# A change to a kernel

A Trainium2 kernel in Tile. Each change is traced through the code before it is run; then its result is given, and at the end why.

## The inputs

From the reference program:

~~~python
kernel_name = 'mk_gnn_ffn_d2_gnn_r32_6ed72a'
~~~

The reference program's inputs, by name, type and shape:

~~~text
x: float32 [3125, 256]
src: int32 [50000]
dst: int32 [50000]
edge_attr_3: float32 [50000, 3]
edge_type_64: int32 [50000]
L0_gnn_query_emb: float32 [256]
L0_gnn_Wq: float32 [256, 256]
L0_gnn_bq: float32 [256]
L0_gnn_Wk: float32 [256, 256]
L0_gnn_bk: float32 [256]
L0_gnn_Wv: float32 [256, 256]
L0_gnn_bv: float32 [256]
L0_gnn_rel_w: float32 [64, 64]
L0_gnn_Wo: float32 [256, 256]
L0_gnn_bo: float32 [256]
L0_gnn_gamma: float32 [256]
L0_gnn_beta: float32 [256]
L0_ffn_attention_mask: float32 [8, 1, 1, 128]
L0_ffn_wr: float32 [256, 1]
L0_ffn_br: float32 [1]
L0_ffn_w1: float32 [256, 1024]
L0_ffn_b1: float32 [1024]
L0_ffn_w2: float32 [1024, 256]
L0_ffn_b2: float32 [256]
L1_gnn_lin_src_w0: float32 [64, 64]
L1_gnn_lin_src_w1: float32 [64, 64]
L1_gnn_lin_dst_w0: float32 [64, 64]
L1_gnn_lin_dst_w1: float32 [64, 64]
L1_gnn_tp1_w00: float32 [64, 64]
L1_gnn_tp1_w11: float32 [64, 64]
L1_gnn_tp1_w01: float32 [64, 64]
L1_gnn_tp1_w10: float32 [64, 64]
L1_gnn_tp2_w00: float32 [64, 64]
L1_gnn_tp2_w11: float32 [64, 64]
L1_gnn_tp2_w01: float32 [64, 64]
L1_gnn_tp2_w10: float32 [64, 64]
L1_gnn_lin_hidden_w0: float32 [64, 64]
L1_gnn_lin_hidden_w1: float32 [64, 64]
L1_gnn_lin_scalar_w: float32 [64, 64]
L1_ffn_Wr: float32 [256, 8]
L1_ffn_W1s: float32 [256, 1024]
L1_ffn_b1s: float32 [1024]
L1_ffn_W2s: float32 [1024, 256]
L1_ffn_b2s: float32 [256]
L1_ffn_W1p: float32 [8, 256, 1024]
L1_ffn_b1p: float32 [8, 1024]
L1_ffn_W2p: float32 [8, 1024, 256]
L1_ffn_b2p: float32 [8, 256]
~~~

## The kernel

This version passes the check below. Parts that the changes do not touch are left out, as marked.

~~~python
import math
from contextlib import ExitStack
import numpy as np
import concourse.bass as bass
import concourse.tile as tile
from concourse import mybir
F32 = mybir.dt.float32
F32R = mybir.dt.float32r
BF = mybir.dt.bfloat16
I32 = mybir.dt.int32
AF = mybir.ActivationFunctionType
OP = mybir.AluOpType
AX = mybir.AxisListType
PSUM = bass.MemoryType.PSUM
DRAM = bass.MemoryType.DRAM
N, D, E = 3125, 256, 50000
NT = (N + 127) // 128
NPAD = NT * 128
LAST = N - (NT - 1) * 128
NS = 392
NG = NS // 4
NB = 8
NBAT = (NG + NB - 1) // NB
BIG = 3.0e38
PADV = 1 << 20
EPS = 1e-5
NSL, NST = 32, 28
def dap(a, off, ap):
    return bass.AP(tensor=a.tensor, offset=a.offset + off, ap=ap)
class Kern:
    def __init__(self, tc, a, out):
        self.tc, self.nc, self.a, self.out = tc, tc.nc, a, out
    def pool(self, name, bufs=1, space=None, ctx=None, side=None):
# ... lines 34 to 39 stand in the diff
        c = self.cp = self.pool("consts")
        self.dp = self.pool("dram", space=DRAM)
        ji = c.tile([128, 128], I32, name="ji")
        nc.gpsimd.iota(ji, pattern=[[1, 128]], base=0, channel_multiplier=-1)
        self.idf = c.tile([128, 128], F32, name="idf")
        nc.vector.tensor_scalar(self.idf, ji, 0.0, None, op0=OP.is_equal)
        self.idb = c.tile([128, 128], BF, name="idb")
        nc.vector.tensor_copy(self.idb, self.idf)
        self.iof = c.tile([128, 128], F32, name="iof")
        nc.gpsimd.iota(self.iof, pattern=[[1, 128]], base=0, channel_multiplier=0,
                       allow_small_or_imprecise_dtypes=True)
        self.iop = c.tile([128, 1], F32, name="iop")
        nc.gpsimd.iota(self.iop, pattern=[[1, 1]], base=0, channel_multiplier=1,
                       allow_small_or_imprecise_dtypes=True)
# ... lines 54 to 59 left out
        self.ones = c.tile([128, 128], F32, name="ones")
        nc.vector.memset(self.ones, 1.0)
    def split(self, pool, src, shape, name, bufs=None, lo_engine=None):
        nc = self.nc
        kw = {} if bufs is None else {"bufs": bufs}
        hi = pool.tile(shape, F32R, name=name + "h", **kw)
        lo = pool.tile(shape, F32R, name=name + "l", **kw)
        nc.scalar.copy(hi, src)
        (lo_engine or nc.vector).tensor_tensor(lo, src, hi.bitcast(F32), op=OP.subtract)
        return hi, lo
    def mm3(self, out, lh, ll, rh, rl, start, stop):
        nc = self.nc
# ... lines 72 to 91 stand in the diff
                nc.scalar.activation(y[:, t, :], x[:, t, :], AF.Identity, bias=mb[:, i:i + 1], scale=rs[:, i:i + 1])
            else:
                nc.vector.tensor_scalar(y[:, t, :], x[:, t, :], rs[:, i:i + 1], mb[:, i:i + 1],
                                        op0=OP.mult, op1=OP.add)
    def meta(self):
        nc, a, dp = self.nc, self.a, self.dp
        cp = self.mp = self.pool("metac")
        src, dst, typ, att = a["src"], a["dst"], a["edge_type_64"], a["edge_attr_3"]
        self.srcT = cp.tile([128, NS], I32, name="srcT")
# ... lines 101 to 105 left out
        self.sh = cp.tile([128, NS, 3], F32, name="sh")
# ... lines 107 to 117 left out
            def rows(dest, ap, w, wid, base=0):
                for j in range(3):
                    lo = 1 if (base < 0 and j == 0) else 0
                    nc.sync.dma_start(dest[lo:128, j, 0:wid], dap(ap, w * (128 * (128 * j + lo) + base),
                                                                 [[128 * w, 128 - lo], [1, wid]]))
                if base < 0:
                    nc.sync.dma_start(dest[0:1, 0, w:wid], dap(ap, 0, [[wid, 1], [1, wid - w]]))
                nc.sync.dma_start(dest[0:6, 3, 0:wid], dap(ap, w * (128 * 384 + base), [[128 * w, 6], [1, wid]]))
                k = w * (E - 128 * 390 - base)
                nc.sync.dma_start(dest[6:7, 3, 0:k], dap(ap, w * (128 * 390 + base), [[k, 1], [1, k]]))
# ... lines 128 to 166 left out
            dg = p.tile([128, 4, 128], F32, name="dg")
# ... lines 168 to 176 left out
                    pt = ps.tile([128, 128], F32, name="pt", tag="ps")
# ... lines 178 to 210 left out
            po = ps.tile([128, NG], F32, name="po", tag="ps")
# ... lines 212 to 249 left out
        nc, a, cp, dp = self.nc, self.a, self.cp, self.dp
        self.qtab = dp.tile([NPAD + 128, 256], F32, name="qtab")
        self.kvtab = dp.tile([NPAD, 512], F32, name="kvtab")
        self.nfd = dp.tile([NPAD, 256], F32, name="nfd")
# ... lines 254 to 258 left out
            nf = p.tile([128, NT, 256], F32, name="nf0")
# ... lines 260 to 292 left out
                    pt = ps.tile([128, 2, 128], F32, name="pt")
# ... lines 294 to 302 left out
                    kv = w.tile([128, 512], F32, name="kv")
# ... lines 304 to 308 left out
    def gnn0(self):
        nc, a, tc = self.nc, self.a, self.tc
        self.agg0 = self.dp.tile([N + 128, 264], F32, name="agg0")
        PF = 3
        with ExitStack() as ctx:
# ... lines 314 to 335 left out
            DG, TY, QW, KV, OT, OY, QE, RE, SC, EX, US, CV, PN, OH = ({} for _ in range(14))
# ... lines 337 to 372 left out
                    SC[b] = w2.tile([128, 4, 32], F32, name="sc")
# ... lines 374 to 406 left out
            def msteps(b):
# ... lines 408 to 440 left out
                scan(ff, PN[b][:, 0], st, CV[b][:, 0:1], False)
                scan(fb, PN[b][:, 1], st, CV[b][:, 1:2], True)
                nc.vector.tensor_tensor(ff, ff, fb, op=OP.max)
                nc.vector.tensor_tensor(ff, st, ff, op=OP.subtract)
                nc.scalar.activation(fb, ff, AF.Exp)
                ex = mi[:, 128:256]
                nc.tensor.transpose(ex, fb, self.idf)
# ... lines 448 to 472 stand in the diff
                PA[g] = pa
            def evac(g):
                AB[g] = w2.tile([128, 260], F32, name="ab")
                nc.scalar.copy(AB[g], PA.pop(g))
            def comb(g):
                b, i = divmod(g, NB)
                pu = PU[g] = p1.tile([128, 260], F32, name="pu")
                nc.tensor.matmul(pu, lhsT=TG.pop(g), rhs=AB.pop(g), start=True, stop=True)
                if g and i:
                    nc.tensor.matmul(pu[0:1, :], lhsT=self.oc[:, g:g + 1], rhs=US[g - 1], start=False, stop=True,
                                     skip_group_check=True)
                elif g:
# ... lines 485 to 493 stand in the diff
                rv = nc.sync.value_load(self.bg[0:1, g:g + 1], min_val=0, max_val=N)
                nc.sync.dma_start(self.agg0[bass.ds(rv, 128), 0:260], US[g])
            AB, PA = {}, {}
# ... lines 497 to 499 left out
            def pump():
                if mq and next(mq[0], mq) is mq:
                    mq.pop(0)
# ... lines 503 to 539 left out
    def tile_rows(self, t):
        return LAST if t == NT - 1 else 128
    def ffn_weights(self, p, w1, w2, name, stage, bufs=None):
        nc = self.nc
        kw = {} if bufs is None else {"bufs": bufs}
        res = []
        for nm, src, shape, pat in (("1", w1, [128, 2, 1024], "(c p) f -> p c f"),
                                    ("2", w2, [128, 8, 256], "(c p) f -> p c f")):
            f = stage.tile(shape, F32, name=name + nm + "f", tag="stage")
            nc.sync.dma_start(f, src.rearrange(pat, p=128))
            hi = p.tile(shape, F32R, name=name + nm + "h", **kw)
            lo = p.tile(shape, F32R, name=name + nm + "l", **kw)
            nc.scalar.copy(hi, f)
            nc.vector.tensor_tensor(lo, f, hi.bitcast(F32), op=OP.subtract)
            if nm == "1":
                res.append([lambda c, s, t=t: t[:, c, s] for t in (hi, lo)])
            else:
                res.append([lambda f, t=t: t[:, f, :] for t in (hi, lo)])
        return res
    def xsplit(self, w, ps, tiles, name):
        nc = self.nc
        n = 128 * len(tiles)
        pt = ps.tile([128, 2, 256], F32, name="pt")
        for i, xt in enumerate(tiles):
            for c in range(2):
                nc.tensor.transpose(pt[:, c, 128 * i:128 * i + 128], xt[:, 128 * c:128 * c + 128], self.idf)
        hi = w.tile([128, 2, 256], F32R, name=name + "h")
        lo = w.tile([128, 2, 256], F32R, name=name + "l")
        nc.scalar.copy(hi[:, :, 0:n], pt[:, :, 0:n])
        nc.vector.tensor_tensor(lo[:, :, 0:n], pt[:, :, 0:n], hi[:, :, 0:n].bitcast(F32), op=OP.subtract)
        return hi, lo, n
    def ffn(self, w, ph, py, xh, xl, n, w1, w2, b1, act, emit, bias=None):
        nc = self.nc
        hs = []
        for f2 in range(4):
            p = ph.tile([128, 2, 256], F32, name="ph")
            for k in range(2):
                f = 2 * f2 + k
                for c in range(2):
                    s = slice(128 * f, 128 * f + 128)
                    self.mm3(p[:, k, 0:n], w1[0](c, s), w1[1](c, s), xh[:, c, 0:n], xl[:, c, 0:n],
                             c == 0, c == 1)
            h = w.tile([128, 2, 256], F32, name="h")
# ... lines 583 to 590 stand in the diff
        y = py.tile([128, 2, 256], F32, name="py")
        for i in range(n // 128):
            if bias is not None:
                nc.tensor.matmul(y[:, i, :], lhsT=bias[0][i], rhs=bias[1], start=True, stop=False)
            for f in range(8):
                s = slice(128 * i, 128 * i + 128)
                hh, hl = hs[f // 2]
                self.mm3(y[:, i, :], hh[:, f % 2, s], hl[:, f % 2, s], w2[0](f), w2[1](f),
                         f == 0 and bias is None, f == 7)
            emit(i, y[:, i, :])
    def bcast(self, p, ap, n, name, eng=None):
# ... lines 602 to 743 stand in the diff
        self.ru = gp.tile([128, 128], F32, name="ru")
# ... lines 745 to 826 stand in the diff
        PF = 3
        with ExitStack() as ctx:
            ftp = self.pool("g1ft", bufs=PF + 4, ctx=ctx)
            w2 = self.pool("g1w2", bufs=2, ctx=ctx)
            w3 = self.pool("g1w3", bufs=3, ctx=ctx)
            pp = self.pool("g1pp", bufs=1, space=PSUM, ctx=ctx)
            FT, XT, HT, EO, G3, OR, OC_, AB, TG, US, PA, PU = ({} for _ in range(12))
# ... lines 834 to 839 left out
            def dots(g):
                sh = self.sh[:, 4 * g:4 * g + 4, :, None].to_broadcast([128, 4, 3, 64])
# ... lines 842 to 863 left out
                nm = w3.tile([128, 4], F32, name="nm")
# ... lines 865 to 895 left out
                pa = PA[g] = pp.tile([128, 256], F32, name="pa")
# ... lines 897 to 915 left out
                pu = PU[g] = pp.tile([128, 256], F32, name="pu")
# ... lines 917 to 978 left out
            pt = ps.tile([128, 2, 256], F32, name="pt")
# ... lines 980 to 988 left out
                    f = stg.tile([128, 1024], F32, name="stg")
# ... lines 990 to 1006 left out
                    ag = w.tile([128, 256], F32, name="ag", bufs=3)
# ... lines 1008 to 1014 left out
                    pl = ps.tile([128, 2, 256], F32, name="py")
# ... lines 1016 to 1025 left out
            cd = p.tile([128, 8, NT], F32, name="cd")
# ... lines 1027 to 1056 left out
            tri = p.tile([128, 128], F32, name="tri")
            nc.vector.tensor_scalar(tri, self.iof, self.iop, None, op0=OP.is_gt)
            fl = lambda x: x.rearrange("p e t -> p (e t)")
            pr = ps.tile([128, 2, 256], F32, name="pt")
# ... lines 1061 to 1110 left out
                pm = ps.tile([128, 2, 256], F32, name="pt")
# ... lines 1112 to 1127 left out
                def emit(i, y):
                    nc.vector.tensor_copy(yt[:, i, :], y)
                    if i:
                        nc.scalar.dma_start(self.ybuf[256 * s:256 * s + 256].rearrange("(i p) d -> p i d", p=128), yt)
# ... lines 1132 to 1164 left out
        nv = nc.values_load(self.badi, min_val=0, max_val=1 << 20)
# ... lines 1166 to 1217 left out
    def general0(self):
        nc, a = self.nc, self.a
        def body(p, ps, off, n, gather, across, eq, old):
# ... lines 1221 to 1230 left out
            sc = p.tile([128, 4], F32, name="gsc")
# ... lines 1232 to 1236 left out
            for h in range(4):
                nc.vector.tensor_tensor(t, msk, across(sc[:, h:h + 1]), op=OP.add)
                nc.vector.tensor_reduce(mx[:, h:h + 1], t, axis=AX.X, op=OP.max)
            new = p.tile([128, 264], F32, name="gnew")
            nc.vector.tensor_tensor(new[:, 260:264], mx, old[:, 260:264], op=OP.max)
            s1 = p.tile([128, 4], F32, name="gs1")
            nc.vector.tensor_tensor(s1, old[:, 260:264], new[:, 260:264], op=OP.subtract)
# ... lines 1244 to 1258 stand in the diff
    def general1(self):
        nc, a = self.nc, self.a
        def body(p, ps, off, n, gather, across, eq, old):
            ft = p.tile([128, 576], F32, name="gft")
            gather(ft[:, 0:512], self.ftab, 0)
# ... lines 1264 to 1315 left out
            pa = ps.tile([128, 256], F32, name="gpa1")
# ... lines 1317 to 1320 left out
    def body(self):
        ET = mybir.EngineType
        tc = self.tc
        with ExitStack() as outer:
            self.ctx = outer
            self.consts()
            with ExitStack() as ctx:
                self.ctx = ctx
                self.meta()
                self.qkv()
                with tc.manual_schedule(engines={ET.SP, ET.Pool}):
                    self.gnn0()
# ... lines 1333 to 1339 stand in the diff
                self.general1()
            self.ctx = outer
            self.moe()
NAMES = ["x", "src", "dst", "edge_attr_3", "edge_type_64"] + ["L0_gnn_" + k for k in (
    "query_emb", "Wq", "bq", "Wk", "bk", "Wv", "bv", "rel_w", "Wo", "bo", "gamma", "beta")] + [
    "L0_ffn_" + k for k in ("wr", "br", "w1", "b1", "w2", "b2")] + ["L1_gnn_" + k for k in (
    "lin_src_w0", "lin_src_w1", "tp1_w00", "tp1_w11", "tp1_w01", "tp1_w10", "tp2_w00", "tp2_w11", "tp2_w01",
    "tp2_w10", "lin_hidden_w0", "lin_hidden_w1", "lin_scalar_w")] + ["L1_ffn_" + k for k in (
# ... lines 1348 to 1362 left out
~~~

## The check

Each version is built for the chip and then run in the instruction-level simulator with its race detector on. The run must end, and the outputs must be finite and agree with the reference within bounds. A version can fail by a data race, a semaphore race, a deadlock, NaN or inf, wrong values, a read of memory that it has not written, or a refusal by the build. The simulator fills memory that was never written with NaN and refuses most reads of bytes that still belong to an earlier tile. Tile gives a tile its slot at its first write; tiles of one tag take their slots in the order in which the code first writes them, while other ready work may be reordered; a deadlock over slots is found when the kernel is built. The race detector takes semaphore waits and drains, with what follows from them, as order. Queue order serves between TensorE's matmuls and transposes, except in the row-tile case below; on another engine it does not order a compute instruction's write after an earlier compute instruction's read, whatever the distance. It also counts as data races, when nothing orders them, two engines on one PSUM bank and 32-partition quadrant, reads included; two matmuls from different row tiles of one tiling mode into one bank and quadrant; and two Pool instructions in which different Q7 cores both read or both write the same 16 partitions, the cores being counted from each operand's start partition. A wait on an engine's compute instruction covers its earlier compute instructions. Most reads of SBUF or PSUM bytes last written under another tensor's name are refused, padding included.

## Change 1, to the kernel above

~~~diff
--- before.py
+++ after.py
@@ -34,6 +34,8 @@
         kw = {} if space is None else {"space": space}
         if side is not None:
             kw["side"] = side
+        if space != DRAM:
+            kw["reuse_waits"] = "tile"
         return (ctx or self.ctx).enter_context(self.tc.tile_pool(name=name, bufs=bufs, **kw))
     def consts(self):
         nc = self.nc
@@ -72,20 +74,37 @@
         nc.tensor.matmul(out, lhsT=lh, rhs=rh, start=start, stop=False)
         nc.tensor.matmul(out, lhsT=lh, rhs=rl, start=False, stop=False)
         nc.tensor.matmul(out, lhsT=ll, rhs=rh, start=False, stop=stop)
+    def rsqrt(self, pool, v, n, nm):
+        nc = self.nc
+        i = pool.tile([128, n], I32, name=nm + "ri")
+        nc.vector.tensor_scalar(i, v.bitcast(I32), 1, None, op0=OP.arith_shift_right)
+        nc.vector.tensor_scalar(i, i, -1.0, float(0x5F3759DF), op0=OP.mult, op1=OP.add)
+        y = i.bitcast(F32)
+        t = pool.tile([128, n], F32, name=nm + "rt")
+        for _ in range(3):
+            nc.vector.scalar_tensor_tensor(t, y, -0.5, y, op0=OP.mult, op1=OP.mult)
+            nc.vector.tensor_tensor(t, t, v, op=OP.mult)
+            nc.vector.scalar_tensor_tensor(y, t, 1.5, y, op0=OP.add, op1=OP.mult)
+        return y
+    def stats(self, pool, tiles, nm):
+        nc = self.nc
+        n = len(tiles)
+        mv = pool.tile([128, n, 2], F32, name=nm + "mv")
+        for i, x in enumerate(tiles):
+            st = pool.tile([128, 6], F32, name=nm + "st", bufs=4)
+            nc.vector.bn_stats(st, x)
+            nc.vector.bn_aggr(mv[:, i, :], st)
+        v = pool.tile([128, n], F32, name=nm + "v")
+        nc.vector.tensor_scalar(v, mv[:, :, 1], EPS, None, op0=OP.add)
+        return mv[:, :, 0], self.rsqrt(pool, v, n, nm)
+    def shift(self, pool, mean, rs, nm):
+        mb = pool.tile([128, mean.shape[-1]], F32, name=nm + "mb")
+        self.nc.vector.scalar_tensor_tensor(mb, mean, -1.0, rs, op0=OP.mult, op1=OP.mult)
+        return mb
     def layernorm(self, pool, x, y, t0, t1, nm):
         nc = self.nc
-        n = t1 - t0
-        mv = pool.tile([128, n, 2], F32, name=nm + "mv")
-        for t in range(t0, t1):
-            st = pool.tile([128, 6], F32, name=nm + "st", bufs=4)
-            nc.vector.bn_stats(st, x[:, t, :])
-            nc.vector.bn_aggr(mv[:, t - t0, :], st)
-        rs = pool.tile([128, n], F32, name=nm + "rs")
-        nc.vector.tensor_scalar(rs, mv[:, :, 1], EPS, None, op0=OP.add)
-        nc.scalar.activation(rs, rs, AF.Sqrt)
-        nc.vector.reciprocal(rs, rs)
-        mb = pool.tile([128, n], F32, name=nm + "mb")
-        nc.vector.scalar_tensor_tensor(mb, mv[:, :, 0], -1.0, rs, op0=OP.mult, op1=OP.mult)
+        mean, rs = self.stats(pool, [x[:, t, :] for t in range(t0, t1)], nm)
+        mb = self.shift(pool, mean, rs, nm)
         for t in range(t0, t1):
             i = t - t0
             if t % 2:
@@ -448,25 +467,22 @@
                 yield
                 EX[b] = w3.tile([128, 4, 32], F32, name="ex")
                 nc.scalar.copy(fl(EX[b]), ex)
-            VE, TG, PU = {}, {}, {}
+            TG, PU = {}, {}
             def vex(g, half):
                 b, i = divmod(g, NB)
                 if half == 0:
-                    VE[g] = w2.tile([128, 4, 4, 65], F32, name="ve")
-                    nc.vector.tensor_copy(VE[g][:, :, :, 64],
+                    nc.vector.tensor_copy(KV[g][:, :, 252:256],
                                           EX[b][:, :, 4 * i:4 * i + 4].rearrange("p h s -> p s h"))
-                ve = VE[g]
                 for s in (2 * half, 2 * half + 1):
                     for h in range(4):
-                        nc.scalar.activation(ve[:, s, h, 0:64], KV[g][:, s, 256 + 64 * h:320 + 64 * h], AF.Copy,
-                                             scale=EX[b][:, h, 4 * i + s:4 * i + s + 1])
+                        v = KV[g][:, s, 256 + 64 * h:320 + 64 * h]
+                        nc.scalar.activation(v, v, AF.Copy, scale=EX[b][:, h, 4 * i + s:4 * i + s + 1])
             def aggr(g):
                 b, i = divmod(g, NB)
-                ve = VE.pop(g)
                 pa = p1.tile([128, 260], F32, name="pa")
                 for s in range(4):
                     nc.tensor.matmul(pa[32 * s:32 * s + 32, :], lhsT=OH[b][:, 4 * i + s, :],
-                                     rhs=ve[:, s].rearrange("p h d -> p (h d)"), start=True, stop=True,
+                                     rhs=KV[g][:, s, 252:512], start=True, stop=True,
                                      tile_position=(0, 32 * s))
                 TG[g] = w3.tile([128, 128], F32, name="tg")
                 nc.vector.tensor_scalar(TG[g], self.iof, self.valc[:, g:g + 1], None, op0=OP.is_equal)
@@ -485,9 +501,9 @@
                     of = w2.tile([128, 4], F32, name="of")
                     nc.vector.tensor_scalar(of, CV[b][:, 2:6], self.oc[:, g:g + 1], None, op0=OP.mult)
                     for h in range(4):
-                        nc.tensor.matmul(pu[0:1, 65 * h:65 * h + 65], lhsT=of[:, h:h + 1],
-                                         rhs=US[g - 1][:, 65 * h:65 * h + 65], start=False, stop=True,
-                                         skip_group_check=True)
+                        for sl in (slice(h, h + 1), slice(4 + 64 * h, 68 + 64 * h)):
+                            nc.tensor.matmul(pu[0:1, sl], lhsT=of[:, h:h + 1], rhs=US[g - 1][:, sl], start=False,
+                                             stop=True, skip_group_check=True)
             def fin(g):
                 US[g] = w3.tile([128, 260], F32, name="us")
                 nc.scalar.copy(US[g], PU.pop(g))
@@ -583,8 +599,8 @@
             for k in range(2):
                 f = 2 * f2 + k
                 nc.scalar.activation(h[:, k, 0:n], p[:, k, 0:n], act, bias=b1[:, f:f + 1])
-            hh = w.tile([128, 2, 256], F32R, name="hh", bufs=6)
-            hl = w.tile([128, 2, 256], F32R, name="hl", bufs=6)
+            hh = w.tile([128, 2, 256], F32R, name="hh", bufs=5)
+            hl = w.tile([128, 2, 256], F32R, name="hl", bufs=5)
             nc.scalar.copy(hh[:, :, 0:n], h[:, :, 0:n])
             nc.vector.tensor_tensor(hl[:, :, 0:n], h[:, :, 0:n], hh[:, :, 0:n].bitcast(F32), op=OP.subtract)
             hs.append((hh, hl))
@@ -602,142 +618,205 @@
         t = p.tile([128, n], F32, name=name)
         (eng or self.nc.sync).dma_start(t, dap(ap, 0, [[0, 128], [1, n]]))
         return t
-    def colload(self, p, ap, k, name):
+    def colload(self, p, ap, k, name, eng=None):
         t = p.tile([128, k], F32, name=name)
-        self.nc.sync.dma_start(t, dap(ap, 0, [[1, 128], [128, k]]))
+        (eng or self.nc.sync).dma_start(t, dap(ap, 0, [[1, 128], [128, k]]))
         return t
     def mid(self):
         nc, a, cp, dp = self.nc, self.a, self.cp, self.dp
         KK = 1561
         x2 = self.x2
+        self.ftab = dp.tile([NPAD, 512], F32, name="ftab")
         with ExitStack() as ctx:
             p = self.pool("mid", ctx=ctx)
             w = self.pool("midw", bufs=2, ctx=ctx)
-            stg = self.pool("mids", ctx=ctx)
             ps = self.pool("midp", bufs=2, space=PSUM, ctx=ctx)
-            wof = stg.tile([128, 2, 256], F32, name="wof", tag="stage")
-            nc.sync.dma_start(wof, a["L0_gnn_Wo"].rearrange("(c p) f -> p c f", p=128))
-            woh, wol = self.split(p, wof, [128, 2, 256], "wo")
-            w1, w2 = self.ffn_weights(p, a["L0_ffn_w1"], a["L0_ffn_w2"], "f0", stg)
-            b1 = self.colload(p, a["L0_ffn_b1"], 8, "b1")
-            b2 = self.bcast(p, a["L0_ffn_b2"], 256, "b2")
-            bo = self.bcast(p, a["L0_gnn_bo"], 256, "bo")
-            gam = self.bcast(p, a["L0_gnn_gamma"], 256, "gam")
-            bet = self.bcast(p, a["L0_gnn_beta"], 256, "bet")
-            wr = self.bcast(p, a["L0_ffn_wr"], 256, "wr")
-            br = self.bcast(p, a["L0_ffn_br"], 1, "br")
+            with ExitStack() as c2:
+                stg = self.pool("mids", ctx=c2)
+                wof = stg.tile([128, 2, 256], F32, name="wof")
+                nc.sync.dma_start(wof, a["L0_gnn_Wo"].rearrange("(c p) f -> p c f", p=128))
+                woh, wol = self.split(p, wof, [128, 2, 256], "wo")
+                w1, w2 = self.ffn_weights(p, a["L0_ffn_w1"], a["L0_ffn_w2"], "f0", stg)
+                wxh, wxl = self.g1weights(p, stg, ps)
+            q = nc.scalar
+            b1 = self.colload(p, a["L0_ffn_b1"], 8, "b1", q)
+            b2 = self.bcast(p, a["L0_ffn_b2"], 256, "b2", q)
+            bo = self.bcast(p, a["L0_gnn_bo"], 256, "bo", q)
+            gam = self.bcast(p, a["L0_gnn_gamma"], 256, "gam", q)
+            bet = self.bcast(p, a["L0_gnn_beta"], 256, "bet", q)
+            wr = self.bcast(p, a["L0_ffn_wr"], 256, "wr", q)
+            br = self.bcast(p, a["L0_ffn_br"], 1, "br", q)
             xu = p.tile([128, NT, 256], F32, name="xu")
-            r = x2
             wv = p.tile([128, NT], F32, name="wv")
             CH = 5
-            for t0 in range(0, NT, CH):
-                for t in range(t0, t0 + CH):
-                    rows = self.tile_rows(t)
-                    ag = w.tile([128, 4, 65], F32, name="ag", bufs=3)
-                    v = w.tile([128, 256], F32, name="v", bufs=3)
-                    nf = w.tile([128, 256], F32, name="nf", bufs=3)
-                    if rows < 128:
-                        nc.gpsimd.memset(ag, 0.0)
-                    nc.sync.dma_start(ag[:rows].rearrange("p h d -> p (h d)"), self.agg0[128 * t:128 * t + rows, 0:260])
-                    nc.sync.dma_start(v, self.kvtab[128 * t:128 * t + 128, 256:512])
-                    nc.sync.dma_start(nf, self.nfd[128 * t:128 * t + 128, :])
-                    no = w.tile([128, 4], F32, name="no", bufs=3)
-                    rd = w.tile([128, 4], F32, name="rd", bufs=3)
-                    nc.vector.tensor_scalar(no, ag[:, :, 64], 0.0, None, op0=OP.is_equal)
-                    nc.vector.tensor_tensor(rd, ag[:, :, 64], no, op=OP.add)
-                    nc.vector.reciprocal(rd, rd)
-                    m = w.tile([128, 256], F32, name="m", bufs=3)
-                    nc.vector.tensor_tensor(m.rearrange("p (h d) -> p h d", h=4), ag[:, :, 0:64],
-                                            rd[:, :, None].to_broadcast([128, 4, 64]), op=OP.mult)
-                    nc.vector.scalar_tensor_tensor(m, v, no[:, 0:1], m, op0=OP.mult, op1=OP.add)
-                    mh, ml, _ = self.xsplit(w, ps, [m], "m")
-                    po = ps.tile([128, 2, 256], F32, name="po")
-                    for c in range(2):
-                        self.mm3(po[:, 0, :], mh[:, c, 0:128], ml[:, c, 0:128], woh[:, c, :], wol[:, c, :],
-                                 c == 0, c == 1)
-                    nc.gpsimd.tensor_tensor(nf, nf, bo, op=OP.add)
-                    nc.vector.tensor_tensor(r[:, t, :], po[:, 0, :], nf, op=OP.add)
-                self.layernorm(w, r, r, t0, t0 + CH, "lnr")
-                for t in range(t0, t0 + CH):
-                    rows = self.tile_rows(t)
-                    x = w.tile([128, 256], F32, name="xin", bufs=3)
-                    if rows < 128:
-                        nc.gpsimd.memset(x, 0.0)
-                    nc.sync.dma_start(x[:rows], a["x"][128 * t:128 * t + rows, :])
-                    nc.gpsimd.tensor_tensor(x, x, bet, op=OP.add)
-                    nc.vector.tensor_tensor(r[:, t, :], r[:, t, :], gam, op=OP.mult)
-                    nc.vector.tensor_tensor(r[:, t, :], r[:, t, :], x, op=OP.add)
-                self.layernorm(w, r, xu, t0, t0 + CH, "lnu")
-                for t in range(t0, t0 + CH):
+            def front(t0):
+                ld = {}
+                for n_ in ("ag", "v", "nf", "x"):
+                    ld[n_] = w.tile([128, CH, 260 if n_ == "ag" else 256], F32, name=n_,
+                                    bufs=1 if n_ in ("v", "nf") else 2)
+                rows = lambda ap: ap.rearrange("(t p) d -> p t d", p=128)
+                full = CH if t0 + CH < NT else CH - 1
+                r0, r1 = 128 * t0, 128 * (t0 + full)
+                for n_, ap in (("ag", self.agg0[:, 0:260]), ("x", a["x"])):
+                    if full < CH:
+                        nc.gpsimd.memset(ld[n_][:, full, :], 0.0)
+                        nc.sync.dma_start(ld[n_][:LAST, full, :], ap[r1:N])
+                    nc.sync.dma_start(ld[n_][:, 0:full, :], rows(ap[r0:r1]))
+                nc.sync.dma_start(ld["v"], rows(self.kvtab[r0:r0 + 128 * CH, 256:512]))
+                nc.sync.dma_start(ld["nf"], rows(self.nfd[r0:r0 + 128 * CH, :]))
+                den, m = ld["ag"][:, :, 0:4], ld["ag"][:, :, 4:260]
+                no = w.tile([128, CH, 4], F32, name="no")
+                rd = w.tile([128, CH, 4], F32, name="rd")
+                nc.vector.tensor_scalar(no, den, 0.0, None, op0=OP.is_equal)
+                nc.vector.tensor_tensor(rd, den, no, op=OP.add)
+                nc.vector.reciprocal(rd, rd)
+                for i in range(CH):
+                    nc.scalar.activation(ld["v"][:, i, :], ld["v"][:, i, :], AF.Copy, scale=no[:, i, 0:1])
+                m4 = m.rearrange("p t (h d) -> p t h d", h=4)
+                nc.vector.tensor_tensor(m4, m4, rd[:, :, :, None].to_broadcast([128, CH, 4, 64]), op=OP.mult)
+                nc.gpsimd.tensor_tensor(m, m, ld["v"], op=OP.add)
+                nc.gpsimd.tensor_tensor(ld["nf"], ld["nf"], bo[:, None, :].to_broadcast([128, CH, 256]), op=OP.add)
+                nc.gpsimd.tensor_tensor(ld["x"], ld["x"], bet[:, None, :].to_broadcast([128, CH, 256]), op=OP.add)
+                for i0 in range(0, CH, 2):
+                    k = min(2, CH - i0)
+                    mh, ml, _ = self.xsplit(w, ps, [m[:, i0 + j, :] for j in range(k)], "x")
+                    po = ps.tile([128, 2, 256], F32, name="po", bufs=1)
+                    for j in range(k):
+                        s = slice(128 * j, 128 * j + 128)
+                        for c in range(2):
+                            self.mm3(po[:, j, :], mh[:, c, s], ml[:, c, s], woh[:, c, :], wol[:, c, :],
+                                     c == 0, c == 1)
+                    nc.vector.tensor_tensor(x2[:, t0 + i0:t0 + i0 + k, :], po[:, 0:k, :], ld["nf"][:, i0:i0 + k, :],
+                                            op=OP.add)
+                T = range(t0, t0 + CH)
+                mean, rs = self.stats(w, [x2[:, t, :] for t in T], "s1")
+                nm = w.tile([128, CH], F32, name="nm")
+                nc.vector.tensor_scalar(nm, mean, -1.0, None, op0=OP.mult)
+                for i, t in enumerate(T):
+                    nc.vector.scalar_tensor_tensor(x2[:, t, :], x2[:, t, :], nm[:, i:i + 1], gam,
+                                                   op0=OP.add, op1=OP.mult)
+                    nc.vector.scalar_tensor_tensor(x2[:, t, :], x2[:, t, :], rs[:, i:i + 1], ld["x"][:, i, :],
+                                                   op0=OP.mult, op1=OP.add)
+                mean, rs = self.stats(w, [x2[:, t, :] for t in T], "s2")
+                mb = self.shift(w, mean, rs, "s2")
+                for i, t in enumerate(T):
+                    nc.scalar.activation(xu[:, t, :], x2[:, t, :], AF.Identity, bias=mb[:, i:i + 1],
+                                         scale=rs[:, i:i + 1])
                     j = w.tile([128, 256], F32, name="junk")
                     nc.vector.scalar_tensor_tensor(j, xu[:, t, :], 1.0, wr, op0=OP.mult, op1=OP.mult,
                                                    accum_out=wv[:, t:t + 1])
-            nc.vector.tensor_scalar(wv, wv, br, None, op0=OP.add)
-            wk = p.tile([128, NT], F32, name="wk")
-            pad = p.tile([128, 1], F32, name="pad")
-            nc.vector.tensor_scalar(pad, self.iop, LAST - 0.5, -BIG, op0=OP.is_gt, op1=OP.mult)
-            nc.vector.tensor_copy(wk, wv)
-            nc.vector.tensor_tensor(wk[:, NT - 1:NT], wk[:, NT - 1:NT], pad, op=OP.add)
-            wb = p.tile([128, NT, 128], F32, name="wb")
-            for t0 in range(0, NT, 4):
-                n = min(4, NT - t0)
-                pt = ps.tile([128, 4, 128], F32, name="pt")
-                for k in range(n):
-                    nc.tensor.transpose(pt[:, k, :], wk[:, t0 + k:t0 + k + 1].to_broadcast([128, 128]), self.idf)
-                nc.scalar.copy(wb[:, t0:t0 + n, :], pt[:, 0:n, :])
-            cnt = p.tile([128, NT], F32, name="cnt")
-            for t in range(NT):
-                j = w.tile([128, NT * 128], BF, name="junkb", bufs=1)
-                nc.vector.tensor_scalar(j, wb.rearrange("p t q -> p (t q)"), wk[:, t:t + 1], 0.0, op0=OP.is_gt,
-                                        op1=OP.add, accum_out=cnt[:, t:t + 1])
-            cand = p.tile([128, NT], F32, name="cand")
-            nc.vector.tensor_scalar(cand, cnt, KK - 0.5, None, op0=OP.is_lt)
-            cc = p.tile([128, NT], F32, name="cc")
-            nc.vector.tensor_scalar(cc, cnt, 1.0, None, op0=OP.add)
-            nc.vector.tensor_tensor(cc, cc, cand, op=OP.mult)
-            c1 = p.tile([128, 1], F32, name="c1")
-            nc.vector.tensor_reduce(c1, cc, axis=AX.X, op=OP.max)
-            pt = ps.tile([128, 4, 128], F32, name="pt")
-            nc.tensor.transpose(pt[:, 0, :], c1.to_broadcast([128, 128]), self.idf)
-            am = p.tile([128, 1], F32, name="am")
-            nc.vector.tensor_reduce(am, pt[:, 0, :], axis=AX.X, op=OP.max)
-            eq = p.tile([128, NT], F32, name="eq")
-            nc.vector.tensor_scalar(eq, cc, am, None, op0=OP.is_equal)
-            tri = p.tile([128, 128], F32, name="tri")
-            nc.vector.tensor_scalar(tri, self.iof, self.iop, None, op0=OP.is_gt)
-            pp = ps.tile([128, 4, 128], F32, name="pt")
-            nc.tensor.matmul(pp[:, 0, 0:NT], lhsT=tri, rhs=eq, start=True, stop=True)
-            nc.tensor.matmul(pp[:, 1, 0:NT], lhsT=self.ones, rhs=eq, start=True, stop=True)
-            ex = p.tile([128, NT + 1], F32, name="exs")
-            zz = p.tile([128, NT], F32, name="zz")
-            nc.vector.memset(ex, 0.0)
-            nc.vector.memset(zz, 1.0)
-            nc.vector.tensor_tensor_scan(ex[:, 1:], zz, pp[:, 1, 0:NT], 0.0, op0=OP.mult, op1=OP.add)
-            pos = p.tile([128, NT], F32, name="pos")
-            nc.vector.tensor_tensor(pos, pp[:, 0, 0:NT], ex[:, 0:NT], op=OP.add)
-            lim = p.tile([128, 1], F32, name="lim")
-            nc.vector.tensor_scalar(lim, am, -1.0, KK + 1.0 - 0.5, op0=OP.mult, op1=OP.add)
-            nc.vector.tensor_scalar(pos, pos, lim, None, op0=OP.is_lt)
-            nc.vector.tensor_tensor(pos, pos, eq, op=OP.mult)
-            sel = p.tile([128, NT], F32, name="sel")
-            nc.vector.tensor_scalar(sel, cc, am, None, op0=OP.is_lt)
-            nc.vector.tensor_tensor(sel, sel, cand, op=OP.mult)
-            nc.vector.tensor_tensor(sel, sel, pos, op=OP.add)
-            nc.vector.tensor_tensor(sel, sel, wv, op=OP.mult)
-            for t0 in range(0, NT, 2):
+                    nc.gpsimd.tensor_tensor(x2[:, t, :], x2[:, t, :], xu[:, t, :], op=OP.add)
+            def ffn0(t0):
                 ts = [t for t in (t0, t0 + 1) if t < NT]
-                xh, xl, n = self.xsplit(w, ps, [xu[:, t, :] for t in ts], "m")
-                def emit(i, y, ts=ts):
-                    t = ts[i]
-                    yb = w.tile([128, 256], F32, name="yb")
-                    nc.vector.tensor_tensor(yb, y, b2, op=OP.add)
-                    nc.gpsimd.tensor_tensor(xu[:, t, :], xu[:, t, :], x2[:, t, :], op=OP.add)
-                    nc.vector.scalar_tensor_tensor(x2[:, t, :], yb, sel[:, t:t + 1], xu[:, t, :],
+                xh, xl, n = self.xsplit(w, ps, [xu[:, t, :] for t in ts], "x")
+                def emit(i, y):
+                    nc.vector.tensor_tensor(xu[:, ts[i], :], y, b2, op=OP.add)
+                self.ffn(w, ps, ps, xh, xl, n, w1, w2, b1, AF.Gelu_apprx_tanh, emit)
+            def topk():
+                nc.vector.tensor_scalar(wv, wv, br, None, op0=OP.add)
+                wk = p.tile([128, NT], F32, name="wk")
+                pad = p.tile([128, 1], F32, name="pad")
+                nc.vector.tensor_scalar(pad, self.iop, LAST - 0.5, -BIG, op0=OP.is_gt, op1=OP.mult)
+                nc.vector.tensor_copy(wk, wv)
+                nc.vector.tensor_tensor(wk[:, NT - 1:NT], wk[:, NT - 1:NT], pad, op=OP.add)
+                wb = p.tile([128, NT, 128], F32, name="wb")
+                for t0 in range(0, NT, 4):
+                    n = min(4, NT - t0)
+                    pt = ps.tile([128, 4, 128], F32, name="pt")
+                    for k in range(n):
+                        nc.tensor.transpose(pt[:, k, :], wk[:, t0 + k:t0 + k + 1].to_broadcast([128, 128]), self.idf)
+                    nc.scalar.copy(wb[:, t0:t0 + n, :], pt[:, 0:n, :])
+                pi = p.tile([128, 1], I32, name="tpi")
+                nc.vector.tensor_copy(pi, self.iop)
+                pre = p.tile([128, 1], I32, name="tpre")
+                nc.vector.memset(pre, 0)
+                cd = p.tile([128, 1], I32, name="tcd")
+                tm = p.tile([128, 1], I32, name="ttm")
+                ct = p.tile([128, 1], F32, name="tct")
+                dg = p.tile([128, 1], I32, name="tdg")
+                junk = p.tile([128, NT * 128], BF, name="junkb")
+                def to_float(o, key):
+                    nc.vector.tensor_scalar(o, key, 31, None, op0=OP.arith_shift_right)
+                    nc.vector.tensor_scalar(o, o, 0, None, op0=OP.bitwise_not)
+                    nc.vector.tensor_scalar(o, o, -2147483648, None, op0=OP.bitwise_or)
+                    nc.vector.tensor_tensor(o, o, key, op=OP.bitwise_xor)
+                for sh, dig in ((25, 128), (18, 128), (11, 128), (4, 128), (0, 16)):
+                    nc.vector.tensor_scalar(cd, pi, sh, None, op0=OP.logical_shift_left)
+                    nc.vector.tensor_tensor(cd, cd, pre, op=OP.bitwise_or)
+                    to_float(tm, cd)
+                    nc.vector.tensor_scalar(junk, wb.rearrange("p t q -> p (t q)"), tm.bitcast(F32), 0.0, op0=OP.is_ge,
+                                            op1=OP.add, accum_out=ct)
+                    nc.vector.tensor_scalar(ct, ct, KK - 0.5, None, op0=OP.is_gt)
+                    nc.vector.memset(ct[0:1, :], 0.0)
+                    pt = ps.tile([128, 4, 128], F32, name="pt")
+                    nc.tensor.matmul(pt[:, 0, 0:1], lhsT=self.ones[0:dig, :], rhs=ct[0:dig, :], start=True, stop=True)
+                    nc.vector.tensor_copy(dg, pt[:, 0, 0:1])
+                    nc.vector.tensor_scalar(dg, dg, sh, None, op0=OP.logical_shift_left)
+                    nc.vector.tensor_tensor(pre, pre, dg, op=OP.bitwise_or)
+                to_float(tm, pre)
+                thr = tm.bitcast(F32)
+                eq = p.tile([128, NT], F32, name="eq")
+                nc.vector.tensor_scalar(eq, wk, thr, None, op0=OP.is_equal)
+                sel = p.tile([128, NT], F32, name="sel")
+                ngt = p.tile([128, 1], F32, name="ngt")
+                nc.vector.tensor_scalar(sel, wk, thr, 0.0, op0=OP.is_gt, op1=OP.add, accum_out=ngt)
+                tri = p.tile([128, 128], F32, name="tri")
+                nc.vector.tensor_scalar(tri, self.iof, self.iop, None, op0=OP.is_gt)
+                pp = ps.tile([128, 4, 128], F32, name="pt")
+                nc.tensor.matmul(pp[:, 0, 0:NT], lhsT=tri, rhs=eq, start=True, stop=True)
+                nc.tensor.matmul(pp[:, 1, 0:NT], lhsT=self.ones, rhs=eq, start=True, stop=True)
+                nc.tensor.matmul(pp[:, 2, 0:1], lhsT=self.ones, rhs=ngt, start=True, stop=True)
+                ex = p.tile([128, NT + 1], F32, name="exs")
+                nc.vector.memset(ex, 0.0)
+                nc.vector.tensor_tensor_scan(ex[:, 1:], self.ones[:, 0:NT], pp[:, 1, 0:NT], 0.0,
+                                             op0=OP.mult, op1=OP.add)
+                pos = p.tile([128, NT], F32, name="pos")
+                nc.vector.tensor_tensor(pos, pp[:, 0, 0:NT], ex[:, 0:NT], op=OP.add)
+                nc.vector.tensor_scalar(pos, pos, pp[:, 2, 0:1], KK - 0.5, op0=OP.add, op1=OP.is_lt)
+                nc.vector.tensor_tensor(pos, pos, eq, op=OP.mult)
+                nc.vector.tensor_tensor(sel, sel, pos, op=OP.add)
+                nc.vector.tensor_tensor(sel, sel, wv, op=OP.mult)
+                return sel
+            def back(T, sel):
+                for t in T:
+                    nc.vector.scalar_tensor_tensor(x2[:, t, :], xu[:, t, :], sel[:, t:t + 1], x2[:, t, :],
                                                    op0=OP.mult, op1=OP.add)
-                self.ffn(w, ps, ps, xh, xl, n, w1, w2, b1, AF.Gelu_apprx_tanh, emit)
-    def g1prep(self):
+                mean, rs = self.stats(w, [x2[:, t, :] for t in T], "s3")
+                mb = self.shift(w, mean, rs, "s3")
+                for i, t in enumerate(T):
+                    f = xu[:, t, :]
+                    nc.scalar.activation(f, x2[:, t, :], AF.Identity, bias=mb[:, i:i + 1], scale=rs[:, i:i + 1])
+                    nc.gpsimd.tensor_tensor(x2[:, t, :], x2[:, t, :], f, op=OP.add)
+                fh, fl, _ = self.xsplit(w, ps, [xu[:, t, :] for t in T], "x")
+                po = ps.tile([128, 2, 256], F32, name="po", bufs=1)
+                row = w.tile([128, 2, 512], F32, name="row")
+                for i, t in enumerate(T):
+                    s = slice(128 * i, 128 * i + 128)
+                    for c in range(2):
+                        self.mm3(po[:, i, :], fh[:, c, s], fl[:, c, s], wxh[:, c, :], wxl[:, c, :], c == 0, c == 1)
+                    nc.gpsimd.tensor_copy(row[:, i, 0:192].rearrange("p (m u) -> p m u", m=3),
+                                          xu[:, t, 64:256].rearrange("p (u m) -> p m u", m=3))
+                    nc.gpsimd.tensor_copy(row[:, i, 448:512], xu[:, t, 0:64])
+                k = len(T)
+                nc.scalar.copy(row[:, 0:k, 192:448], po[:, 0:k, :])
+                nc.sync.dma_start(self.ftab[128 * T[0]:128 * (T[0] + k)].rearrange("(t p) d -> p t d", p=128),
+                                  row[:, 0:k, :])
+            order = []
+            nf0 = 0
+            for c in range(NT // CH):
+                front(CH * c)
+                while c < NT // CH - 1 and 2 * nf0 + 2 <= CH * (c + 1):
+                    ffn0(2 * nf0)
+                    nf0 += 1
+            sel = topk()
+            NB2 = (NT + 1) // 2
+            done = 0
+            for i in range(nf0, NB2):
+                ffn0(2 * i)
+            for i in range(NB2):
+                back([t for t in (2 * i, 2 * i + 1) if t < NT], sel)
+    def g1weights(self, keep, p, ps):
         nc, a, dp = self.nc, self.a, self.dp
-        self.ftab = dp.tile([NPAD, 512], F32, name="ftab")
         gp = self.mp
         self.wab = gp.tile([128, 128], F32, name="wab")
         self.lsc = gp.tile([128, 64], F32, name="lsc")
@@ -745,82 +824,61 @@
         wxd = dp.tile([256, 256], F32, name="wxd")
         im, it, s3 = 1.0 / 8.0, 1.0 / math.sqrt(128.0), 1.0 / math.sqrt(3.0)
         c1 = im * im * it
-        x2 = self.x2
-        with ExitStack() as ctx:
-            p = self.pool("g1s", ctx=ctx)
-            w = self.pool("g1sw", bufs=2, ctx=ctx)
-            ps = self.pool("g1sp", bufs=2, space=PSUM, ctx=ctx)
-            M = {}
-            for n_ in ("lin_src_w0", "lin_src_w1", "tp1_w00", "tp1_w11", "tp1_w01", "tp1_w10", "tp2_w00", "tp2_w11",
-                       "tp2_w01", "tp2_w10", "lin_hidden_w0", "lin_hidden_w1"):
-                M[n_] = p.tile([64, 64], F32, name=n_)
-                nc.sync.dma_start(M[n_], a["L1_gnn_" + n_])
-            for k in range(2):
-                nc.sync.dma_start(self.lsc[64 * k:64 * k + 64, :], a["L1_gnn_lin_scalar_w"])
-            nc.vector.tensor_scalar(self.lsc[0:64], self.lsc[0:64], im, None, op0=OP.mult)
-            nc.vector.tensor_scalar(self.lsc[64:128], self.lsc[64:128], 0.01, -im, op0=OP.mult, op1=OP.mult)
-            def prod(lhsT, rhs, name, scale, out=None):
-                m, n = lhsT.shape[-1], rhs.shape[-1]
-                q = ps.tile([128, 128], F32, name="q")
-                nc.tensor.matmul(q[:m, :n], lhsT=lhsT, rhs=rhs, start=True, stop=True)
-                t = p.tile([m, n], F32, name=name) if out is None else out
-                nc.vector.tensor_scalar(t, q[:m, :n], scale, None, op0=OP.mult)
-                return t
-            def tr(x, name):
-                q = ps.tile([128, 128], F32, name="q")
-                nc.tensor.transpose(q[:64, :64], x, self.idf[0:64, 0:64])
-                t = p.tile([64, 64], F32, name=name)
-                nc.vector.tensor_copy(t, q[:64, :64])
-                return t
-            l0, l1 = tr(M["lin_src_w0"], "l0t"), tr(M["lin_src_w1"], "l1t")
-            zab = p.tile([64, 128], F32, name="zab")
-            prod(M["tp1_w00"], l0, "", c1, zab[:, 0:64])
-            prod(M["tp1_w11"], l1, "", c1 * s3, zab[:, 64:128])
-            prod(zab, M["lin_hidden_w0"], "", 1.0, self.wab[:, 0:64])
-            nc.vector.tensor_scalar(self.wab[:, 64:128], self.wab[:, 0:64], -1.0, None, op0=OP.mult)
-            wabT = prod(M["lin_hidden_w0"], zab, "wabT", 1.0)
-            zc = prod(M["tp1_w01"], l0, "zc", c1)
-            zd = prod(M["tp1_w10"], l1, "zd", c1)
-            wcT = p.tile([64, 128], F32, name="wcT")
-            nc.vector.memset(wcT, 0.0)
-            prod(M["lin_hidden_w1"], zc, "", 1.0, wcT[:, 0:64])
-            wdT = p.tile([64, 128], F32, name="wdT")
-            nc.vector.memset(wdT, 0.0)
-            prod(M["lin_hidden_w1"], zd, "", 1.0, wdT[:, 64:128])
-            t11 = p.tile([64, 64], F32, name="t11")
-            nc.vector.tensor_scalar(t11, M["tp2_w11"], s3, None, op0=OP.mult)
-            for o_, l2, r1, r2 in ((0, wdT, M["tp2_w00"], t11), (64, wcT, M["tp2_w01"], M["tp2_w10"])):
-                q = ps.tile([128, 128], F32, name="q")
-                nc.tensor.matmul(q[:, 0:64], lhsT=wabT, rhs=r1, start=True, stop=False)
-                nc.tensor.matmul(q[:, 0:64], lhsT=l2, rhs=r2, start=False, stop=True)
-                nc.vector.tensor_scalar(self.ru[:, o_:o_ + 64], q[:, 0:64], it, None, op0=OP.mult)
-            r2 = prod(wcT[:, 0:64], t11, "r2", it)
-            u3 = prod(wdT[:, 64:128], M["tp2_w10"], "u3", it)
-            z = p.tile([128, 512], F32, name="zz")
-            nc.gpsimd.memset(z, 0.0)
-            nc.sync.dma_start(wxd.rearrange("(c p) f -> p c f", p=128), z.rearrange("p (c f) -> p c f", c=2))
-            nc.sync.dma_start(wxd[0:64, 192:256], r2)
-            for m in range(3):
-                nc.sync.dma_start(dap(wxd, (64 + m) * 256 + 64 * m, [[768, 64], [1, 64]]), u3)
-            wx = p.tile([128, 2, 256], F32, name="wx")
-            nc.sync.dma_start(wx, wxd.rearrange("(c p) f -> p c f", p=128))
-            wxh, wxl = self.split(p, wx, [128, 2, 256], "wx")
-            CH = 5
-            f = p.tile([128, NT, 256], F32, name="f")
-            for t0 in range(0, NT, CH):
-                self.layernorm(w, x2, f, t0, t0 + CH, "ln2")
-                for t in range(t0, t0 + CH):
-                    fh, fl, _ = self.xsplit(w, ps, [f[:, t, :]], "f")
-                    q = ps.tile([128, 256], F32, name="qx")
-                    for c in range(2):
-                        self.mm3(q, fh[:, c, 0:128], fl[:, c, 0:128], wxh[:, c, :], wxl[:, c, :], c == 0, c == 1)
-                    row = w.tile([128, 512], F32, name="row")
-                    nc.gpsimd.tensor_copy(row[:, 0:192].rearrange("p (m u) -> p m u", m=3),
-                                          f[:, t, 64:256].rearrange("p (u m) -> p m u", m=3))
-                    nc.scalar.copy(row[:, 192:448], q)
-                    nc.gpsimd.tensor_copy(row[:, 448:512], f[:, t, 0:64])
-                    nc.sync.dma_start(self.ftab[128 * t:128 * t + 128, :], row)
-                    nc.gpsimd.tensor_tensor(x2[:, t, :], x2[:, t, :], f[:, t, :], op=OP.add)
+        M = {}
+        for n_ in ("lin_src_w0", "lin_src_w1", "tp1_w00", "tp1_w11", "tp1_w01", "tp1_w10", "tp2_w00", "tp2_w11",
+                   "tp2_w01", "tp2_w10", "lin_hidden_w0", "lin_hidden_w1"):
+            M[n_] = p.tile([64, 64], F32, name=n_)
+            nc.sync.dma_start(M[n_], a["L1_gnn_" + n_])
+        for k in range(2):
+            nc.sync.dma_start(self.lsc[64 * k:64 * k + 64, :], a["L1_gnn_lin_scalar_w"])
+        nc.vector.tensor_scalar(self.lsc[0:64], self.lsc[0:64], im, None, op0=OP.mult)
+        nc.vector.tensor_scalar(self.lsc[64:128], self.lsc[64:128], 0.01, -im, op0=OP.mult, op1=OP.mult)
+        def prod(lhsT, rhs, name, scale, out=None):
+            m, n = lhsT.shape[-1], rhs.shape[-1]
+            q = ps.tile([128, 128], F32, name="po", bufs=1)
+            nc.tensor.matmul(q[:m, :n], lhsT=lhsT, rhs=rhs, start=True, stop=True)
+            t = p.tile([m, n], F32, name=name) if out is None else out
+            nc.vector.tensor_scalar(t, q[:m, :n], scale, None, op0=OP.mult)
+            return t
+        def tr(x, name):
+            q = ps.tile([128, 128], F32, name="po", bufs=1)
+            nc.tensor.transpose(q[:64, :64], x, self.idf[0:64, 0:64])
+            t = p.tile([64, 64], F32, name=name)
+            nc.vector.tensor_copy(t, q[:64, :64])
+            return t
+        l0, l1 = tr(M["lin_src_w0"], "l0t"), tr(M["lin_src_w1"], "l1t")
+        zab = p.tile([64, 128], F32, name="zab")
+        prod(M["tp1_w00"], l0, "", c1, zab[:, 0:64])
+        prod(M["tp1_w11"], l1, "", c1 * s3, zab[:, 64:128])
+        prod(zab, M["lin_hidden_w0"], "", 1.0, self.wab[:, 0:64])
+        nc.vector.tensor_scalar(self.wab[:, 64:128], self.wab[:, 0:64], -1.0, None, op0=OP.mult)
+        wabT = prod(M["lin_hidden_w0"], zab, "wabT", 1.0)
+        zc = prod(M["tp1_w01"], l0, "zc", c1)
+        zd = prod(M["tp1_w10"], l1, "zd", c1)
+        wcT = p.tile([64, 128], F32, name="wcT")
+        nc.vector.memset(wcT, 0.0)
+        prod(M["lin_hidden_w1"], zc, "", 1.0, wcT[:, 0:64])
+        wdT = p.tile([64, 128], F32, name="wdT")
+        nc.vector.memset(wdT, 0.0)
+        prod(M["lin_hidden_w1"], zd, "", 1.0, wdT[:, 64:128])
+        t11 = p.tile([64, 64], F32, name="t11")
+        nc.vector.tensor_scalar(t11, M["tp2_w11"], s3, None, op0=OP.mult)
+        for o_, l2, r1, r2 in ((0, wdT, M["tp2_w00"], t11), (64, wcT, M["tp2_w01"], M["tp2_w10"])):
+            q = ps.tile([128, 128], F32, name="po", bufs=1)
+            nc.tensor.matmul(q[:, 0:64], lhsT=wabT, rhs=r1, start=True, stop=False)
+            nc.tensor.matmul(q[:, 0:64], lhsT=l2, rhs=r2, start=False, stop=True)
+            nc.vector.tensor_scalar(self.ru[:, o_:o_ + 64], q[:, 0:64], it, None, op0=OP.mult)
+        r2 = prod(wcT[:, 0:64], t11, "r2", it)
+        u3 = prod(wdT[:, 64:128], M["tp2_w10"], "u3", it)
+        z = p.tile([128, 512], F32, name="zz")
+        nc.gpsimd.memset(z, 0.0)
+        nc.sync.dma_start(wxd.rearrange("(c p) f -> p c f", p=128), z.rearrange("p (c f) -> p c f", c=2))
+        nc.sync.dma_start(wxd[0:64, 192:256], r2)
+        for m in range(3):
+            nc.sync.dma_start(dap(wxd, (64 + m) * 256 + 64 * m, [[768, 64], [1, 64]]), u3)
+        wx = p.tile([128, 2, 256], F32, name="wx")
+        nc.sync.dma_start(wx, wxd.rearrange("(c p) f -> p c f", p=128))
+        return self.split(keep, wx, [128, 2, 256], "wx")
     def gnn1(self):
         nc, a, tc = self.nc, self.a, self.tc
         self.agg1 = self.dp.tile([N + 128, 256], F32, name="agg1")
@@ -1244,15 +1302,15 @@
             nc.scalar.activation(s1, s1, AF.Exp)
             nc.vector.tensor_tensor(sc, sc, new[:, 260:264], op=OP.subtract)
             nc.scalar.activation(sc, sc, AF.Exp)
-            ve = p.tile([128, 4, 65], F32, name="gve")
-            nc.vector.tensor_tensor(ve[:, :, 0:64], kv[:, 256:512].rearrange("p (h d) -> p h d", h=4),
+            v4 = lambda x: x.rearrange("p (h d) -> p h d", h=4)
+            nc.vector.tensor_tensor(v4(kv[:, 256:512]), v4(kv[:, 256:512]),
                                     sc[:, :, None].to_broadcast([128, 4, 64]), op=OP.mult)
-            nc.vector.tensor_copy(ve[:, :, 64], sc)
+            nc.vector.tensor_copy(kv[:, 252:256], sc)
             pa = ps.tile([128, 260], F32, name="gpa")
-            nc.tensor.matmul(pa, lhsT=eq, rhs=ve.rearrange("p h d -> p (h d)"), start=True, stop=True)
-            nv = new[:, 0:260].rearrange("p (h d) -> p h d", h=4)
-            nc.vector.tensor_tensor(nv, old[:, 0:260].rearrange("p (h d) -> p h d", h=4),
-                                    s1[:, :, None].to_broadcast([128, 4, 65]), op=OP.mult)
+            nc.tensor.matmul(pa, lhsT=eq, rhs=kv[:, 252:512], start=True, stop=True)
+            nc.vector.tensor_tensor(new[:, 0:4], old[:, 0:4], s1, op=OP.mult)
+            nc.vector.tensor_tensor(v4(new[:, 4:260]), v4(old[:, 4:260]),
+                                    s1[:, :, None].to_broadcast([128, 4, 64]), op=OP.mult)
             nc.vector.tensor_tensor(new[:, 0:260], new[:, 0:260], pa, op=OP.add)
             return new
         self.general(264, body)
@@ -1333,7 +1391,6 @@
                 self.general0()
                 self.x2 = self.pool("xp", ctx=outer, side="right").tile([128, NT, 256], F32, name="x2")
                 self.mid()
-                self.g1prep()
                 self.zfill()
                 with tc.manual_schedule(engines={ET.SP, ET.Pool}):
                     self.gnn1()
~~~

### Trace

**1. The diff, hunk by hunk.**
- `pool`: non-DRAM pools gain `reuse_waits="tile"`.
- `rsqrt`, `stats`, `shift`: integer seed plus Newton steps replace Sqrt and reciprocal.
- `vex`/`aggr`: the `ve` tile goes; KV columns 252:512 become the matmul operand.
- `comb`: row layout changes from 4×65 to 4 sums followed by 256 values.
- `ffn`: `hh`, `hl` bufs go from 6 to 5.
- `mid`: five-tile chunks, FFN interleaved, new `topk`, `back` absorbs the ftab work; `g1weights` uses tag `po`.
- `general0`: same layout as `comb`. `body`: `g1prep` is removed.

**2. Pool option.** `reuse_waits` reaches every SBUF and PSUM pool. No printed line defines it, so its exact effect is unseen. The dram pool passes `space=DRAM` and does not get it.

**3. rsqrt.** The shift reads v's bits as int32 and writes `i`. Then `i * -1.0 + 0x5F3759DF` is computed in fp32. Both numbers lie near 2^30, so rounding loses about 64 units of a seed whose own error is far larger. Each round forms t = -0.5·y·y·v, then y = (t+1.5)·y. Three rounds take 3.4e-2 to about 1.7e-3, 5e-6 and the fp32 floor. v is at least EPS, so no zero appears. `y` is a bitcast of `i`, the same tensor, so no other name is read.

**4. KV in place.** Does the copy into columns 252:256 destroy K before its dot product? `EX[b]` derives from the batch's scores, which already read `KV[g]`'s K half, so the copy follows them by data. V sits in 256:512 and is scaled element onto itself. The operand `KV[g][:, s, 252:512]` has 260 columns: 4 weights, 256 values. `pa[32*s:...]` covers all 128 partitions over s=0..3, within one bank (1040 bytes). KV now lives until `aggr(g)`. The KV buffer count and the call loop are left out, so that depth cannot be counted.

**5. comb.** `pu` is first written in full by a start=True matmul. For h=0 the slices are 0:1 and 4:68; for h=3 they are 3:4 and 196:260. Together they cover 260 columns once. start=False adds, because the bits were set by the first matmul, and TensorE keeps order.

**6. general0.** `new[:, 0:4]` takes old sums times s1, and 4:260 takes the values; `pa` adds 260 columns in the same order. Column 260:264 still holds the maximum. `front` reads `den` at 0:4 and `m` at 4:260. Writers and reader agree.

**7. ffn buffers.** One call keeps four `hh` and four `hl` live until y's matmuls end. With five slots, the next call's second tile waits for y's reads of this call's first tile, which precede its own work on TensorE. No cycle forms.

**8. PSUM in mid.** `pt` is 2 KiB × 2, `po` × 1, `ph` × 2, `py` × 2: seven banks. The `q` tiles in `prod` and `tr` use tag `po`, bufs=1; each is drained before the next first write.

**9. front, first and last trips.** t0=0: full=5, rows 0:640. t0=20: 25<25 is false, full=4, r0=2560, r1=3072; LAST=53 rows of 3072:3125 land after the memset of slice 4. Thus ag and x are wholly written. kvtab and nfd were read in full 128-row tiles before, and NPAD=3200 bounds 2560+640. The 4-dimensional product matches the rank of gnn1's `[128, 4, 3, 64]` operand. `x2` gets (x2−mean)·gam, then ·rs plus x+bet, as before.

**10. FFN interleave.** c=0: pair (0,1), then (2,3), since 4≤5 and 6>5. c=1: up to tile 9. c=3: up to tile 19. The last chunk's condition is false, and the rest run after `topk`. `emit` overwrites xu with y+b2; the wv reads and the addition into x2 were traced first, so Tile's tracking orders them.

**11. topk keys.** For a key with its top bit set, the mask is 0x80000000 and the float is positive; otherwise the mask is all ones and gives ~key. That map is monotone. Digits cover bits 31–25, 24–18, 17–11, 10–4 and 3–0. Partition p tests digit p; the sum of passes over 1..127 (or 1..15) is the digit. Key 0 in the first round gives 0xFFFFFFFF, a NaN pattern, as scalar. Does it spread? `is_ge` emits 0 or 1, and `ct[0:1]` is then memset to 0. A NaN exists only as bits in `tm[0]`; no result carries it. Digit 127 gives 0x7E000000, finite.

**12. topk selection.** The threshold is the 1561st largest. Ties use pos+ngt < 1560.5, the old limit with am=ngt+1. Padded keys near −3e38 never pass. The PSUM `[P,1]` scalar is a pointer scalar, which does not count as a second PSUM tensor. The scan reads ones from SBUF and one PSUM tensor.

**13. back.** T ends as [24]. `po[:, 0:k]`, `row[:, 0:k]` and ftab rows 3072:3200 agree. Slices 0:192, 192:448 and 448:512 fill each row. x2 accumulates the normalised f, as the removed code did. Both Pool copies and the addition start at partition 0, so cores keep their own partitions.

**14. SBUF space.** mid holds about 92 KB (xu 25600, FFN weights 32768, wo and wx 8192, wb 12800, junkb 6400, constants). midw holds about 75 KB (ag 10400, x 10240, v and nf 10240, hh and hl 20480, row 8192, xh and xl 8192, h 4096). x2 adds 25600, for about 193 KB of about 212,800 bytes. Staging of about 21 KB closes before most of these are written. Whether its range is reserved on top depends on the allocator, and consts and metac are partly omitted, so the total cannot be formed.

**15. g1weights.** `ru`, `wab` and `lsc` go to the still-open `metac` pool, and `wxh`, `wxl` to `mid` through `keep`. The wxd writes precede the wx read through tracked DRAM deps. ftab is now created at mid's start and written before gnn1.

**16. Weighing.** No printed line yields a certain fault. Residual risks are SBUF space, the unseen KV depth and the NaN scalar. The riskiest new access is the overwrite of K columns 252:256; it is closed by the copy's source, `EX[b]`, which depends on the batch's K reads. The forecast is a pass.

Verdict before the run: it passes the check (chance of passing: 70 in 100).

### Result

The version was refused by the build.

~~~text
ValueError: Not enough space for pool "mids" with 20.75 kb per partition, max_allocated=0 in MemoryType.SB. There was 1.46875 kb per partition left
  Pool allocated at kernel.py:39
  line 1417, in kernel: Kern(tc, aps, out).body()
  line 1382, in body: with ExitStack() as outer:
~~~

## Trying a fix

The build has 1.46875 kb per partition left when pool `mids` asks for 20.75. The printed tiles give that size: `wof` 2048 bytes, the shared `stage` tag 8192, and `g1weights`' tiles 11008 (twelve weights 3072, eleven small matrices 3840, `zz` and `wx` 4096), together 21248. `mids` opens while both `mid` and `midw` are open, so it is stacked on about 75 KB of `midw` that the staging block never touches: `split`, `ffn_weights` and `g1weights` take only `p`, `stg` and `ps`. The change's `with ExitStack() as c2:` ends the staging early but opens it after `midw`, which wastes the early end. A repair must free at least 19.28 kb at that moment. Opening `midw` after `c2` closes does so, shrinking no tile and dropping no buffer.

~~~diff
--- before.py
+++ after.py
@@ -630,5 +630,4 @@
         with ExitStack() as ctx:
             p = self.pool("mid", ctx=ctx)
-            w = self.pool("midw", bufs=2, ctx=ctx)
             ps = self.pool("midp", bufs=2, space=PSUM, ctx=ctx)
             with ExitStack() as c2:
@@ -639,4 +638,5 @@
                 w1, w2 = self.ffn_weights(p, a["L0_ffn_w1"], a["L0_ffn_w2"], "f0", stg)
                 wxh, wxl = self.g1weights(p, stg, ps)
+            w = self.pool("midw", bufs=2, ctx=ctx)
             q = nc.scalar
             b1 = self.colload(p, a["L0_ffn_b1"], 8, "b1", q)
~~~

`midw` now takes the bytes that `mids` gives back. The peak is `mid` plus `midw`, which the message shows to fit with 1.46875 kb over; `mids` is far smaller than `midw`. New risk: `midw` tiles lie on staging bytes, so their first writes must wait for the staging reads, which Tile tracks, and every byte read must be freshly written, as the slices are. Faults the space error hid, in `topk` or the in-place KV scaling, remain possible. Chance of passing: 77 in 100.

The patched version produced NaN or inf.

~~~text
NonfiniteError: ttm_14103 has 1 nan elements, 0.78125%
~~~

### A second try, on top of the first

The run shows the first fault gone: the kernel builds, and a second fault that the refusal hid now appears. The message names the tile `ttm`, with 1 NaN in 128 partitions, which is 0.78125%. Step 11 named the bits and judged them harmless. In the round with `sh` 25, `pre` is 0 and `pi` on partition 0 is 0, so `cd` there is 0. `to_float` turns that key into 0xFFFFFFFF, and `tm.bitcast(F32)` hands it to `is_ge` as a NaN scalar; the check refuses the operand, whatever `ct` becomes. Partitions 1 to 127 give finite floats. A repair can give partition 0 a finite key. Its count is never used, because `nc.vector.memset(ct[0:1, :], 0.0)` clears it, so it may repeat digit 1.

~~~diff
--- before.py
+++ after.py
@@ -729,4 +729,5 @@
                 pi = p.tile([128, 1], I32, name="tpi")
                 nc.vector.tensor_copy(pi, self.iop)
+                nc.vector.memset(pi[0:1, :], 1)
                 pre = p.tile([128, 1], I32, name="tpre")
                 nc.vector.memset(pre, 0)
~~~

In the first round partition 0 now holds key 0x02000000, whose float 0xFDFFFFFF is finite. In later rounds `pre` carries a digit of an ordinary score, far from both NaN ranges. The digit sums stay the same, since row 0 of `ct` is still cleared. The memset writes 4 bytes on one partition, ordered after the copy, and costs no space. What remains is a wrong value or a race in the code that follows. Chance of passing: 77 in 100.

The patched version passed the check.

The run confirms that the two patches together satisfy the check; it was not run on a chip. The pool move cures the space shortage; a `midw` write on staging bytes waits for the staging reads of those bytes. The memset makes partition 0's operand finite and leaves the selection unchanged, since `ct[0:1, :]` is cleared anyway. The second patch therefore only quiets the check: it corrects no value that the kernel uses. "a digit of an ordinary score" is a guess about scores not shown.

## Why change 1 failed

Pools open together are charged in full. The rule is read from the build's remaining space and the passing run; the 208 KiB limit is the Trainium skill's SBUF page. Before, the weight products had their own `g1s` pool, opened after `mid` returned, and `mid` and `midw` were smaller.

The check also counts a NaN operand whose result is discarded. Earlier, `is_gt` took scores, not built bit patterns, as scalars.

On a chip. The build refuses this version, so no program exists and nothing reaches a chip.

The trace in hindsight. Step 14 went wrong. It added `mid`, `midw` and `x2` to about 193 KB, then set `mids` aside because "Staging of about 21 KB closes before most of these are written". That treats pool space as taken tile by tile at first write, but the nesting keeps `midw` open around `c2`.

Its own rounded figures were already over: 192600 + 21000 = 213600, against about 212,800.

A byte count of the large printed tiles gives 91392 (`mid`) + 73888 (`midw`) + 25600 (`x2`) + 21248 (`mids`) = 212128. The tile `sh`, at 392 × 3 × 4 = 4704 bytes in `metac`, brings that to 216832. The exact total indeed could not be formed, but that was no reason to stop: a lower bound past the limit could be. Step 16 was therefore wrong to say "No printed line yields a certain fault" and to leave SBUF space as a residual risk.

Step 11 found the NaN and followed it to the selection, where it is indeed harmless. It did not ask whether the check accepts a NaN as an operand. The first try's run shows that it does not, and the patched version, which gives partition 0 a finite key, passes.

To carry over. When a change opens a pool while others are open, or makes one of them larger, add every pool open at that moment in full. Stop once the printed tiles alone pass the limit, even if other tiles are left out. Where a bit pattern is read as a float, look for NaN in the operand itself, not only in the results.
